# A change to a kernel

A Trainium2 kernel in Tile for eight cores. Each change is traced through the code before it is run; then its result is given, and at the end why.

## The inputs

From the reference program:

~~~python
kernel_name = 'mk_decoder_preln_d1_seqx_r4_a5c9f9'
~~~

The reference program's inputs, by name, type and shape, before any split over the cores:

~~~text
x: bfloat16 [16, 256, 256]
ctx_1024: bfloat16 [16, 256, 256]
L0_attn_w_qkv: bfloat16 [256, 768]
L0_attn_w_out: bfloat16 [256, 256]
L0_attn_b_out: bfloat16 [256]
L0_xattn_ln_media_w: bfloat16 [256]
L0_xattn_ln_media_b: bfloat16 [256]
L0_xattn_ln_lat_w: bfloat16 [256]
L0_xattn_ln_lat_b: bfloat16 [256]
L0_xattn_Wq: bfloat16 [256, 512]
L0_xattn_Wk: bfloat16 [256, 512]
L0_xattn_Wv: bfloat16 [256, 512]
L0_xattn_Wout: bfloat16 [512, 256]
L0_ffn_Wm: bfloat16 [256, 256]
L0_ffn_bm: bfloat16 [256]
L0_ffn_expert_emb: bfloat16 [32, 16]
L0_ffn_W1: bfloat16 [16, 32, 128]
L0_ffn_b1: bfloat16 [16, 128]
L0_ffn_W2: bfloat16 [16, 128, 32]
L0_ffn_b2: bfloat16 [16, 32]
L0_ffn_Wo: bfloat16 [256, 256]
L0_ffn_bo: bfloat16 [256]
~~~

## The kernel

This version passes the check below. Parts that the changes do not touch are left out, as marked.

~~~python
import contextlib
import itertools
import numpy as np
from concourse import bass, mybir
from concourse.kernels.custom_comms.operand import DstId, remote_transfer
from concourse.libnrt import (
    TRN2_NUM_CORES_PER_NODE as NODE,
    PhysicalAddress,
    get_dma_mask_from_physical,
    logical_to_physical_core_id,
)
BF = mybir.dt.bfloat16
F32 = mybir.dt.float32
ALU = mybir.AluOpType
ACTF = mybir.ActivationFunctionType
AX = mybir.AxisListType
EPS = 1e-5
RMAX = 1.0e18
RMIN = 1.0e-18
BIG = 1.0e9
def input_shard_spec():
    sh = (("core_a", "core_b", "hbm"), None, None)
    return {"x": sh, "ctx_1024": sh}
# ... lines 24 to 58 left out
def kernel(tc, ins, outs):
# ... lines 60 to 64 left out
    with contextlib.ExitStack() as es:
        pool = lambda n, b, **k: es.enter_context(tc.tile_pool(name=n, bufs=b, **k))
# ... lines 67 to 71 left out
        def ps(g, shape, dt=F32):
            t = mmp.tile([128, 512], F32, name=f"mm{g}", tag=f"mm{g}")
            ap = t[:]
            if dt == BF:
                ap = ap.bitcast(BF)
            n = int(np.prod(shape[1:]))
            ap = ap[:, 0:n]
            if len(shape) == 3:
                ap = ap.rearrange("p (a b) -> p a b", a=shape[1])
            elif len(shape) == 4:
                ap = ap.rearrange("p (a b c) -> p a b c", a=shape[1], b=shape[2])
            return ap
        HM = 12
        def ring(pat, **k):
            return wp.tile([128, 1024], BF, name="hm", tag="hm", bufs=HM)[:].rearrange(pat, **k)
        def bg():
            return big.tile([128, 2, 512], F32, name="bgt", tag="bgt")
        def mm(out, l, r, start=True, stop=True):
            nc.tensor.matmul(out, l, r, start=start, stop=stop)
        def wload(name, src, shape, q=None):
            t = cp.tile(shape, BF, name=name)
            (q or nc.sync).dma_start(out=t[:], in_=src)
            return t
        cf = cp.tile([128, 88], F32, name="cf")
        rt = cp.tile([128, 2, 256], F32, name="rt")
        x_sb = [wload("x0", ins["x"][0].rearrange("(p j) d -> p j d", j=2), [128, 2, 256])]
        nc.scalar.dma_start(out=cf[:], in_=cf_d[:])
        wqkv = cp.tile([128, 2, 768], BF, name="wqkv")
# ... lines 100 to 105 left out
        nhalf = cp.tile([128, 2], F32, name="nhalf")
        nc.gpsimd.memset(nhalf[:], -0.5)
        warm = cp.tile([128, 2], F32, name="warm")
        nc.scalar.activation(warm[:], nhalf[:], ACTF.Exp)
        zero = cp.tile([128, 512], BF, name="zero")
        nc.vector.memset(zero[:].bitcast(F32), 0.0)
        vec = cp.tile([128, 128], BF, name="vec")
# ... lines 113 to 123 left out
        sa = cp.tile([128, 536], F32, name="sa")
        selA = sa[:, 0:512].bitcast(BF).rearrange("p (h m) -> p h m", h=8)
        selG = sa[:, 524:536].bitcast(BF)
        w1 = cp.tile([128, 2, 16, 128], BF, name="w1")
        w1m = cp.tile([128, 6, 128], BF, name="w1m")
        w2 = cp.tile([128, 6, 3, 32], BF, name="w2")
        b1r = cp.tile([128, 128], BF, name="b1r")
        embD = cp.tile([128, 64], BF, name="embD")
        b2bd = cp.tile([128, 2, 128], BF, name="b2bd")
        def load_ffn():
            for t in (embD[:], b2bd[:].rearrange("p c o -> p (c o)"), w1m[:].rearrange("p b i -> p (b i)")):
                nc.gpsimd.memset(t.bitcast(F32), 0.0)
            nc.gpsimd.memset(w2[:, 4:6, 2, :], 0.0)
            for a in range(4):
                nc.sync.dma_start(out=embD[32 * a:32 * a + 32, 16 * a:16 * a + 16], in_=ins["L0_ffn_expert_emb"][:, :])
            for a in range(2):
                nc.sync.dma_start(out=w1[32 * a:32 * a + 32, a], in_=ins["L0_ffn_W1"].rearrange("e d i -> d e i"))
            for a in range(3):
                n = min(6, 16 - 6 * a)
                nc.sync.dma_start(out=w2[:, 0:n, a, :], in_=ins["L0_ffn_W2"][6 * a:6 * a + n].rearrange("b i o -> i b o"))
            nc.sync.dma_start(out=sa[:], in_=sa_d[:])
            nc.sync.dma_start(out=b1r[96:112], in_=ins["L0_ffn_b1"][:, :])
            for a in range(3):
                n = min(6, 16 - 6 * a)
                nc.sync.dma_start(out=w1m[32 * a:32 * a + 32, 0:n], in_=ins["L0_ffn_W1"][6 * a:6 * a + n].rearrange("b d i -> d b i"))
            for h in range(8):
                nc.sync.dma_start(out=b2bd[16 * h:16 * h + 16, h // 4, 32 * (h % 4):32 * (h % 4) + 32], in_=ins["L0_ffn_b2"][:, :])
            nc.sync.dma_start(out=bo[:], in_=ins["L0_ffn_bo"][:].partition_broadcast(128))
        wo = cp.tile([128, 2, 256], BF, name="wo")
        bo = cp.tile([128, 256], BF, name="bo")
        va_ = [cp.tile([128, 2, 16, 17], BF, name=f"va{b}") for b in range(2)]
        xv_ = [cp.tile([128, 4, 8, 65], BF, name=f"xv{b}") for b in range(2)]
        RC = cp.tile([128, 2, 2, 24], F32, name="RC")
        ones = cp.tile([128, 1], BF, name="ones")
        ones_r = cp.tile([1, 128], BF, name="ones_r")
        vecT = cp.tile([128, 26], F32, name="vecT")
        b2T = cp.tile([128, 2, 128], BF, name="b2T")
        b2wo = cp.tile([128, 256], BF, name="b2wo")
# ... lines 162 to 164 left out
        def setup_x():
            pv = ps(0, [128, 128], BF)
            nc.tensor.transpose(pv, vec[:], ident)
            nc.vector.tensor_copy(vecT[:], pv[:, 0:26])
        def setup_ffn():
            nc.sync.dma_start(out=wo[:], in_=ins["L0_ffn_Wo"].rearrange("(c p) n -> p c n", p=128))
            for b in range(6):
                nc.gpsimd.tensor_scalar(w1m[96:112, b, :], b1r[96:112], sa[96:112, 512 + b:513 + b], sa[96:112, 518 + b:519 + b], op0=ALU.mult, op1=ALU.add)
        def setup_b2():
            pb = ps(1, [128, 2, 128], BF)
            for c in range(2):
                nc.tensor.transpose(pb[:, c], b2bd[:, c], ident)
            nc.vector.tensor_copy(b2T[:], pb)
            pw = ps(1, [128, 256])
            for c in range(2):
                mm(pw, b2T[:, c], wo[:, c, :], c == 0, c == 1)
            nc.vector.tensor_copy(b2wo[:], pw)
        def set_ones():
            for v in va_:
                nc.gpsimd.memset(v[:, :, :, 16:17], 1.0)
            for v in xv_:
                nc.gpsimd.memset(v[:, :, :, 64:65], 1.0)
            nc.gpsimd.memset(ones[:], 1.0)
            nc.gpsimd.memset(ones_r[:], 1.0)
        gs = cp.tile([24, 512], BF, name="gs")
        gd = nc.dram_tensor("groups", [24, 512], BF, kind="Internal")
        od = nc.dram_tensor("onehots", [96, 512], BF, kind="Internal")
        hmask = [ring("p (h t) -> p h t", h=4) for _ in range(2)]
        def set_hmask():
            for h in range(8):
                nc.gpsimd.tensor_copy(hmask[h // 4][:, h % 4], cf[:, 80 + h:81 + h].to_broadcast([128, 256]))
        def warm_up(n):
            t = ps(1, [128, 512])
            for _ in range(n):
                mm(t, zero[:, 0:128], zero[:])
        def stats(src, j, mv):
            st = wp.tile([128, 6], F32, name="st", tag="st", bufs=16)
            nc.vector.bn_stats(st[:], src)
            nc.vector.bn_aggr(mv[:, j, :], st[:])
        def ln_factor(mv, tag, double=False):
            ve = wp.tile([128, 2], F32, name="ve", tag="ve" + tag)
            nc.vector.tensor_scalar(ve[:], mv[:, :, 1], 1.0 + EPS if double else 1.0, EPS * EPS if double else EPS, op0=ALU.mult, op1=ALU.add)
            rs = wp.tile([128, 2], F32, name="rs", tag="rs" + tag)
            nc.gpsimd.tensor_tensor(rs[:], ve[:], nhalf[:, 0:2], op=ALU.pow)
            return mv, rs
        def ln_stats(src, tag, factor=True):
            mv = wp.tile([128, 2, 2], F32, name="mv", tag="mv" + tag)
            for j in range(2):
                stats(src[:, j, :], j, mv)
            return ln_factor(mv, tag) if factor else mv
        def ln_apply(b, src, st):
            mv, rs = st
            xn = wp.tile([128, 2, 256], BF, name="xn", tag="xn", bufs=6)
            for j in range(2):
                nc.vector.tensor_scalar(xn[:, j, :], src[:, j, :], mv[:, j, 0:1], rs[:, j:j + 1], op0=ALU.subtract, op1=ALU.mult)
            pt = ps(b, [128, 2, 256], BF)
            for c in range(2):
                for j in range(2):
                    nc.tensor.transpose(pt[:, c, 128 * j:128 * j + 128], xn[:, j, 128 * c:128 * c + 128], ident)
            return pt
        def run(*gens):
            for g in gens:
                for _ in g:
                    pass
        S = [dict() for _ in range(2)]
        def attn_norm(b):
            pt = ln_apply(b, x_sb[b][:], S[b]["st"])
            xnT = wp.tile([128, 2, 256], BF, name="xnT", tag="xnT")
            nc.scalar.copy(xnT[:], pt)
            S[b].update(xnT=xnT, qk=cp.tile([128, 2, 2, 256], BF, name=f"qk{b}"), qT=cp.tile([128, 2, 8, 256], BF, name=f"qT{b}"))
        def attn_qk(b, c2):
            xnT = S[b]["xnT"]
            if (b, c2) == (0, 0):
                t = bg()
                parts = [(slice(0, 2), t[:])]
                outs_ = [t[:, i] for i in range(2)]
            else:
                parts = [(slice(i, i + 1), ps(b, [128, 1, 512])) for i in range(2)]
                outs_ = [p[1][:, 0] for p in parts]
            for i, t in enumerate(outs_):
                o = 256 * i + 128 * c2
                for c in range(2):
                    mm(t[:, 0:256], wqkv[:, c, o:o + 128], xnT[:, c, :], c == 0, c == 1)
                for c in range(2):
                    mm(t[:, 256:512], wr[:, c, o:o + 128], xnT[:, c, :], c == 0, c == 1)
                S[b]["qkp", c2] = parts
                yield
        def attn_rope(b, c2):
            qk, qT = S[b]["qk"], S[b]["qT"]
            t1 = wp.tile([128, 2, 256], BF, name="t1", tag="t1")
            t2 = wp.tile([128, 2, 256], BF, name="t2", tag="t2")
            for sl, t in S[b]["qkp", c2]:
                n = sl.stop - sl.start
                nc.vector.tensor_tensor(t1[:, sl], t[:, :, 0:256], rt[:, 0].unsqueeze(1).to_broadcast([128, n, 256]), op=ALU.mult)
                nc.vector.tensor_tensor(t2[:, sl], t[:, :, 256:512], rt[:, 1].unsqueeze(1).to_broadcast([128, n, 256]), op=ALU.mult)
            nc.vector.tensor_tensor(qk[:, c2], t1[:], t2[:], op=ALU.add)
            for i in range(2):
                nc.vector.tensor_tensor(qT[:, c2, 4 * i:4 * i + 4], qk[:, c2, 0].unsqueeze(1).to_broadcast([128, 4, 256]), hmask[i], op=ALU.mult)
        def attn_v(b):
            xnT = S[b]["xnT"]
            pvv = ps(b, [128, 2, 256])
            for j in range(2):
                for c in range(2):
                    mm(pvv[:, j], xnT[:, c, 128 * j:128 * j + 128], wqkv[:, c, 512:768], c == 0, c == 1)
            (nc.scalar.copy if b else nc.vector.tensor_copy)(va_[b][:, :, :, 0:16], pvv.rearrange("p j (h d) -> p j h d", d=16))
        def new_P():
            return wp.tile([128, 8192], BF, name="P", tag="P")
        def attn_scores(b):
            P = S[b]["P"] = new_P()
            qT, kT = S[b]["qT"], S[b]["qk"]
            for c in range(2):
                for r2 in range(2):
                    for kt in range(2):
                        t = bg()
                        for ri in range(2):
                            h = 4 * r2 + 2 * ri
                            mm(t[:, ri, :], kT[:, c, 1, 128 * kt:128 * kt + 128], qT[:, c, h:h + 2].rearrange("p h t -> p (h t)"))
                        o = 4096 * kt + 2048 * c + 1024 * r2
                        nc.scalar.activation(P[:, o:o + 1024], t[:].rearrange("p r q -> p (r q)"), ACTF.Exp, scale=0.25)
                        yield
        def safe_block(b, s_ps, n, scale, dsts):
            nm = wp.tile([128, 1], F32, name="snm", tag="snm")
            nc.vector.tensor_reduce(nm[:], s_ps, axis=AX.X, op=ALU.max, negate=True)
            nc.vector.tensor_scalar(nm[:], nm[:], scale, None, op0=ALU.mult)
            e = wp.tile([128, 512], BF, name="sex", tag="sex", bufs=1)
            nc.scalar.activation(e[:, 0:n], s_ps, ACTF.Exp, bias=nm[:], scale=scale)
            pt = ps(b, [128, n], BF)
            for k in range(n // 128):
                nc.tensor.transpose(pt[:, 128 * k:128 * k + 128], e[:, 128 * k:128 * k + 128], ident)
            nc.vector.tensor_copy(dsts, pt.rearrange("p (k q) -> p k q", q=128))
        def attn_scores_safe(b):
            P = S[b]["P"] = new_P()
            qT, kT = S[b]["qT"], S[b]["qk"]
            Pv = P[:].rearrange("p (k h q) -> p k h q", k=2, h=16)
            for j in range(2):
                for h in range(16):
                    c = h // 8
                    sp = ps(b, [128, 256])
                    mm(sp, qT[:, c, h % 8, 128 * j:128 * j + 128], kT[:, c, 1, :])
                    safe_block(b, sp, 256, 0.25, Pv[:, :, h, 128 * j:128 * j + 128])
        def attn_out(b):
            s = S[b]
            va = va_[b]
            Pv = s["P"][:].rearrange("p (k h q) -> p k h q", k=2, h=16)
            x1 = s["x1"] = rp.tile([128, 2, 256], F32, name="x1", tag="x1")
            os_, oTs = [], []
            for j in range(2):
                po = ps(b, [128, 16, 17])
                for c in range(2):
                    for h in range(8 * c, 8 * c + 8):
                        for kt in range(2):
                            mm(po[:, h, :], Pv[:, kt, h, 128 * j:128 * j + 128], va[:, kt, h, :], kt == 0, kt == 1)
                    if c == 0:
                        yield
                rc = RC[:, b, j, 0:16]
                nc.vector.reciprocal(rc, po[:, :, 16])
                o = wp.tile([128, 16, 16], BF, name="o", tag=f"o{b}")
                nc.vector.tensor_tensor(o[:], po[:, :, 0:16], rc.unsqueeze(2).to_broadcast([128, 16, 16]), op=ALU.mult)
                os_.append(o)
                yield
            for j in range(2):
                pt2 = ps(b, [128, 2, 128], BF)
                for c in range(2):
                    nc.tensor.transpose(pt2[:, c, :], os_[j][:].rearrange("p h d -> p (h d)")[:, 128 * c:128 * c + 128], ident)
                oT = wp.tile([128, 2, 128], BF, name="oT", tag=f"oT{b}")
                nc.vector.tensor_copy(oT[:], pt2)
                oTs.append(oT)
                yield
            mv = s["zmv"] = wp.tile([128, 2, 2], F32, name="mv", tag="mvz")
            for j in range(2):
                py = ps(b, [128, 256])
                mm(py, ones_r[:], bout[:], True, False)
                for c in range(2):
                    mm(py, oTs[j][:, c, :], wout[:, c, :], False, c == 1)
                nc.vector.tensor_tensor(x1[:, j, :], py, x_sb[b][:, j, :], op=ALU.add)
                stats(x1[:, j, :], j, mv)
                yield
        def x_ctx(b, g):
            kv, xk, xv = S[b]["kv"], S[b]["xk"], S[b]["xv"]
            pt = ln_apply(g, c_sb[b][:], S[b]["cst"])
            yield
            for c in range(2):
                nc.vector.tensor_scalar(kv[:, c, 0:256], pt[:, c, :], vecT[:, 0 + c:1 + c], vecT[:, 2 + c:3 + c], op0=ALU.mult, op1=ALU.add)
            yield
            t = bg()
            tk = t[:].rearrange("p a (m t) -> p (a m) t", m=2)
            for m in range(4):
                for c in range(2):
                    mm(tk[:, m], wk[:, c, 128 * m:128 * m + 128], kv[:, c, 0:256], c == 0, c == 1)
            nc.scalar.copy(xk[:, :, 0:256], tk)
            yield
            t = bg()
            for kt in range(2):
                for c in range(2):
                    mm(t[:, kt], kv[:, c, 128 * kt:128 * kt + 128], wv[:, c, :], c == 0, c == 1)
            nc.scalar.copy(xv[:, 0:2, :, 0:64], t[:].rearrange("p k (h d) -> p k h d", d=64))
        def x_k(b, half, m2, g=None, act=False):
            kv, xk = S[b]["kv"], S[b]["xk"]
            pk = ps(b if g is None else g, [128, 2, 256])
            for mi in range(2):
                m = 2 * m2 + mi
                for c in range(2):
                    mm(pk[:, mi, :], wk[:, c, 128 * m:128 * m + 128], kv[:, c, 256 * half:256 * half + 256], c == 0, c == 1)
            (nc.scalar.copy if act else nc.vector.tensor_copy)(xk[:, 2 * m2:2 * m2 + 2, 256 * half:256 * half + 256], pk)
        def x_v(b, half, g=None, act=False):
            kv, xv = S[b]["kv"], S[b]["xv"]
            for k2 in range(2):
                kt = 2 * half + k2
                pvv = ps(b if g is None else g, [128, 512])
                for c in range(2):
                    mm(pvv, kv[:, c, 128 * kt:128 * kt + 128], wv[:, c, :], c == 0, c == 1)
                (nc.scalar.copy if act else nc.vector.tensor_copy)(xv[:, kt, :, 0:64], pvv.rearrange("p (h d) -> p h d", d=64))
                yield
        def x_norm(b):
            s = S[b]
            st = ln_factor(s["zmv"], "z", True)
            yield
            pt = ln_apply(b, s["x1"][:], st)
            yield
            for c in range(2):
                nc.vector.tensor_scalar(s["kv"][:, c, 256:512], pt[:, c, :], vecT[:, 4 + c:5 + c], vecT[:, 6 + c:7 + c], op0=ALU.mult, op1=ALU.add)
            s["xq"] = ring("p (m t) -> p m t", m=4)
            yield
        def x_q(b, m2):
            kv, xq = S[b]["kv"], S[b]["xq"]
            pk = ps(b, [128, 2, 256])
            for mi in range(2):
                m = 2 * m2 + mi
                for c in range(2):
                    mm(pk[:, mi, :], wq[:, c, 128 * m:128 * m + 128], kv[:, c, 256:512], c == 0, c == 1)
            (nc.scalar.copy if b == m2 == 0 else nc.vector.tensor_copy)(xq[:, 2 * m2:2 * m2 + 2, :], pk)
        def x_scores(b, k2, m2):
            s = S[b]
            xk, xq = s["xk"], s["xq"]
            Pv = s["P"][:].rearrange("p (h k q) -> p h k q", h=8, k=4)
            for c in (2 * m2, 2 * m2 + 1):
                t = bg()
                for ki in range(2):
                    kt = 2 * k2 + ki
                    for r in range(2):
                        mm(t[:, r, 256 * ki:256 * ki + 256], xk[64 * r:64 * r + 64, c, 128 * kt:128 * kt + 128], xq[64 * r:64 * r + 64, c, :])
                nc.scalar.activation(Pv[:, 2 * c:2 * c + 2, 2 * k2:2 * k2 + 2, :].rearrange("p r k q -> p r (k q)"), t[:], ACTF.Exp, scale=0.125)
                yield
        def x_scores_safe(b):
            s = S[b]
            xk, xq = s["xk"], s["xq"]
            Pv = s["P"][:].rearrange("p (h k q) -> p h k q", h=8, k=4)
            for j in range(2):
                for h in range(8):
                    rows = slice(64 * (h % 2), 64 * (h % 2) + 64)
                    sp = ps(b, [128, 512])
                    mm(sp, xq[rows, h // 2, 128 * j:128 * j + 128], xk[rows, h // 2, :])
                    safe_block(b, sp, 512, 0.125, Pv[:, h, :, 128 * j:128 * j + 128])
        def x_out(b):
            s = S[b]
            xv, x1 = s["xv"], s["x1"]
            Pv = s["P"][:].rearrange("p (h k q) -> p h k q", h=8, k=4)
            x2 = s["x2"]
            o2 = [wp.tile([128, 8, 64], BF, name="xo", tag=f"xo{b}") for _ in range(2)]
            for hh in range(2):
                for j in range(2):
                    po = ps(b, [128, 4, 65])
                    for h4 in range(4):
                        h = 4 * hh + h4
                        for kt in range(4):
                            mm(po[:, h4, :], Pv[:, h, kt, 128 * j:128 * j + 128], xv[:, kt, h, :], kt == 0, kt == 3)
                        if h4 == 1:
                            yield
                    rc = RC[:, b, j, 16 + 4 * hh:20 + 4 * hh]
                    nc.vector.reciprocal(rc, po[:, :, 64])
                    nc.vector.tensor_tensor(o2[j][:, 4 * hh:4 * hh + 4, :], po[:, :, 0:64], rc.unsqueeze(2).to_broadcast([128, 4, 64]), op=ALU.mult)
                    yield
            oTs = []
            for j in range(2):
                pt2 = ps(b, [128, 4, 128], BF)
                for c in range(4):
                    nc.tensor.transpose(pt2[:, c, :], o2[j][:].rearrange("p h d -> p (h d)")[:, 128 * c:128 * c + 128], ident)
                oT = wp.tile([128, 4, 128], BF, name="xoT", tag=f"xoT{b}")
                nc.vector.tensor_copy(oT[:], pt2)
                oTs.append(oT)
                yield
            mv = s["fmv"] = wp.tile([128, 2, 2], F32, name="mv", tag="mvf")
            for j in range(2):
                py = ps(b, [128, 256])
                for c in range(4):
                    mm(py, oTs[j][:, c, :], wo2[:, c, :], c == 0, c == 3)
                nc.vector.tensor_tensor(x2[:, j, :], py, x1[:, j, :], op=ALU.add)
                stats(x2[:, j, :], j, mv)
                yield
        def bad_flag():
            rcf = RC[:].rearrange("p b j h -> p (b j h)")
            fx = wp.tile([128, 2], F32, name="fmx", tag="fmx")
            nc.vector.tensor_reduce(fx[:, 0:1], rcf, axis=AX.X, op=ALU.max)
            nc.vector.tensor_reduce(fx[:, 1:2], rcf, axis=AX.X, op=ALU.min)
            g1 = wp.tile([128, 1], F32, name="fg1", tag="fg1")
            nc.vector.tensor_scalar(g1[:], fx[:, 0:1], RMAX, None, op0=ALU.is_le)
            nc.vector.scalar_tensor_tensor(good[:], fx[:, 1:2].to_broadcast([128, 32]), RMIN, g1[:].to_broadcast([128, 32]), op0=ALU.is_ge, op1=ALU.mult)
            with tc.collective(replica_groups=[list(range(8))], shared_outs=[goods[:]], sems=1) as cc:
                inc = cc.remote_dma_broadcast_einops(goods[:], good[:], remote_sem=cc.sems[0], repeat="R p f -> S p R f")
                cc.wait_inc(cc.sems[0], inc, acquire=[goods[:]])
        def bad_sum():
            pf = ps(0, [128, 256])
            mm(pf[0:1, :], ones[:], goods[:].rearrange("p r f -> p (r f)"))
            ft = wp.tile([1, 1], F32, name="fft", tag="fft")
            nc.vector.tensor_reduce(ft[:], pf[0:1, :], axis=AX.X, op=ALU.add)
            nc.vector.tensor_scalar(fl[:], ft[:], 128.0 * 256 - 0.5, None, op0=ALU.is_lt)
        def rexp(x, tmp):
            nc.scalar.activation(x, x, ACTF.Tanh, scale=0.5)
            nc.vector.tensor_scalar(tmp, x, -1.0, 1.0, op0=ALU.mult, op1=ALU.add)
            nc.vector.reciprocal(tmp, tmp)
            nc.vector.scalar_tensor_tensor(x, x, 1.0, tmp, op0=ALU.add, op1=ALU.mult)
        def ffn_pre(b):
            s = S[b]
            st = ln_factor(s["fmv"], "f")
            yield
            pt = ln_apply(b, s["x2"][:], st)
            fT = wp.tile([128, 2, 256], BF, name="fT", tag="fT")
            nc.vector.tensor_copy(fT[:], pt)
            yield
            ph = ps(b, [128, 2, 256])
            for c2 in range(2):
                for c in range(2):
                    mm(ph[:, c2], wm[:, c, 128 * c2:128 * c2 + 128], fT[:, c, :], c == 0, c == 1)
            for c2 in range(2):
                nc.vector.tensor_scalar(s["hT"][:, c2, :], ph[:, c2], vecT[:, 8 + c2:9 + c2], None, op0=ALU.add)
            yield
        def new_R(bs):
            R = new_P()
            for i, b in enumerate(bs):
                S[b]["t4"] = R[:, 4096 * i:4096 * i + 2048].rearrange("p (h t) -> p h t", h=8)
                S[b]["ohT"] = R[:, 4096 * i + 2048:4096 * i + 2816].rearrange("p (k t) -> p k t", k=3)
                nc.gpsimd.memset(R[96:128, 4096 * i:4096 * i + 2048].bitcast(F32), float(np.array([0x3F803F80], np.uint32).view(np.float32)[0]))
        def ffn_route(b):
            s = S[b]
            hT, t4 = s["hT"], s["t4"]
            pl = ps(1, [128, 16, 16])
            for j in range(2):
                for c in range(2):
                    mm(pl[:, 8 * j + 4 * c:8 * j + 4 * c + 4, :].rearrange("p h e -> p (h e)"), hT[:, c, 128 * j:128 * j + 128], embD[:])
            t4v = t4.rearrange("p (c hp) t -> p hp c t", c=2)
            for hp in range(2 if b == 0 else 0, 4):
                for a in range(3):
                    nc.sync.dma_start(out=t4v[32 * a:32 * a + 32, hp], in_=hT[32 * hp:32 * hp + 32])
            B3 = [128, 16, 16]
            f32 = lambda n, shape: wp.tile(shape, F32, name=n, tag=n, bufs=1)
            L, Lm, E = (f32(n, B3) for n in ("L", "Lm", "E"))
            N, D, tp, tq = (f32(n, [128, 16, 8]) for n in ("N", "D", "tp", "tq"))
            mx, w, d, sm = f32("mx", [128, 2, 16]), f32("w", [128, 2, 16]), f32("d12", [128, 16]), f32("sm", [128, 16])
            U, W = (wp.tile([128, 2, 16, 16], BF, name=n, tag=n, bufs=1) for n in "UW")
            wide = lambda a: a.unsqueeze(2).to_broadcast(B3)
            nc.vector.tensor_tensor(L[:], pl, cf[:, 64:80].unsqueeze(1).to_broadcast(B3), op=ALU.add)
            nc.vector.tensor_reduce(mx[:, 0], L[:], axis=AX.X, op=ALU.max)
            nc.gpsimd.tensor_tensor(E[:], L[:], wide(mx[:, 0]), op=ALU.subtract)
            nc.vector.tensor_tensor(U[:, 0], L[:], wide(mx[:, 0]), op=ALU.is_equal)
            nc.vector.scalar_tensor_tensor(Lm[:], U[:, 0], -3.0e38, L[:], op0=ALU.mult, op1=ALU.add)
            nc.vector.tensor_reduce(mx[:, 1], Lm[:], axis=AX.X, op=ALU.max)
            nc.vector.tensor_tensor(d[:], mx[:, 1], mx[:, 0], op=ALU.subtract)
            nc.vector.tensor_tensor(U[:, 1], Lm[:], wide(mx[:, 1]), op=ALU.is_equal)
            s["U"] = U
            yield
            nc.scalar.activation(E[:], E[:], ACTF.Tanh, scale=0.5)
            g = nc.vector
            g.tensor_tensor(tp[:], E[:, :, 0:8], E[:, :, 8:16], op=ALU.mult)
            g.tensor_tensor(tq[:], E[:, :, 0:8], E[:, :, 8:16], op=ALU.add)
            g.tensor_scalar(N[:], tp[:], -1.0, 1.0, op0=ALU.mult, op1=ALU.add)
            g.scalar_tensor_tensor(D[:], tp[:], 1.0, tq[:], op0=ALU.add, op1=ALU.subtract)
            for m in (4, 2, 1):
                lo, hi = slice(0, m), slice(m, 2 * m)
                g.tensor_tensor(tp[:, :, lo], N[:, :, lo], D[:, :, hi], op=ALU.mult)
                g.tensor_tensor(tq[:, :, lo], N[:, :, hi], D[:, :, lo], op=ALU.mult)
                g.tensor_tensor(N[:, :, lo], tp[:, :, lo], tq[:, :, lo], op=ALU.add)
                g.tensor_tensor(D[:, :, lo], D[:, :, lo], D[:, :, hi], op=ALU.mult)
            rexp(d[:], w[:, 1])
            nc.vector.reciprocal(sm[:], N[:, :, 0])
            nc.vector.scalar_tensor_tensor(w[:, 0], D[:, :, 0], 0.5, sm[:], op0=ALU.mult, op1=ALU.mult)
            nc.vector.tensor_tensor(w[:, 1], w[:, 0], d[:], op=ALU.mult)
            for k in range(2):
                nc.vector.tensor_tensor(W[:, k], U[:, k], wide(w[:, k]), op=ALU.mult)
            nc.vector.tensor_tensor(s["wd"][:], W[:, 0], W[:, 1], op=ALU.add)
            Ww = W[:].rearrange("p k h e -> p (k h) e")
            nc.vector.tensor_reduce(s["wa"][:, :, 0:2], Ww[:, :, 0:12].rearrange("p h (a b) -> p h a b", b=6), axis=AX.X, op=ALU.add)
            nc.vector.tensor_reduce(s["wa"][:, :, 2], Ww[:, :, 12:16], axis=AX.X, op=ALU.add)
            yield
        def ffn_turn(b):
            U, ohT = S[b]["U"], S[b]["ohT"]
            pu = ps(1, [128, 2, 256], BF)
            for k in range(2):
                for j in range(2):
                    nc.tensor.transpose(pu[:, k, 128 * j:128 * j + 128], U[:, k, 8 * j:8 * j + 8].rearrange("p h e -> p (h e)"), ident)
            nc.vector.tensor_copy(ohT[:, 0:2], pu)
        def ffn_turn_w(b):
            wd, ohT = S[b]["wd"], S[b]["ohT"]
            pu = ps(1, [128, 256], BF)
            for j in range(2):
                nc.tensor.transpose(pu[:, 128 * j:128 * j + 128], wd[:, 8 * j:8 * j + 8].rearrange("p h e -> p (h e)"), ident)
            nc.vector.tensor_copy(ohT[:, 2], pu)
        def ffn_dense(b):
            s = S[b]
            hT, wd, cmb = s["hT"], s["wd"], s["cmb"]
            acc = wp.tile([128, 2, 4, 32], BF, name="acc", tag="acc", bufs=1)
            for g in range(4):
                y = [ps(b, [128, 4, 4, 32]) for _ in range(2)]
                for ei in range(4):
                    e = 4 * g + ei
                    t = bg()
                    for r in range(2):
                        mm(t[:, r, :], w1[:, r, e, :], hT[:].rearrange("p c t -> p (c t)"))
                    hm = ring("p (r c t) -> p r c t", r=2, c=2)
                    nc.scalar.activation(hm.rearrange("p r c t -> p r (c t)"), t[:], ACTF.Gelu, bias=vecT[:, 10 + e:11 + e])
                    for r in range(2):
                        for j in range(2):
                            for c in range(2):
                                mm(y[r][:, 2 * j + c, ei, :], hm[:, r, c, 128 * j:128 * j + 128], w2[:, e % 6, e // 6, :])
                    yield
                Ym = wp.tile([128, 2, 4, 4, 32], BF, name="Ym", tag="Ym")
                for r in range(2):
                    wv_ = wd[:].rearrange("p (jc hp) e -> p jc hp e", hp=4)[:, :, r, 4 * g:4 * g + 4]
                    nc.vector.tensor_tensor(Ym[:, r], y[r], wv_.unsqueeze(3).to_broadcast([128, 4, 4, 32]), op=ALU.mult)
                y1 = wp.tile([128, 2, 4, 2, 32], BF, name="y1", tag="y1")
                Yv, yv = Ym[:].rearrange("p r g e o -> p (r g) e o"), y1[:].rearrange("p r g e o -> p (r g) e o")
                q = nc.gpsimd if g else nc.vector
                q.tensor_tensor(yv, Yv[:, :, 0:2], Yv[:, :, 2:4], op=ALU.add)
                av = acc[:].rearrange("p r g o -> p (r g) o")
                if g == 0:
                    q.tensor_tensor(av, yv[:, :, 0], yv[:, :, 1], op=ALU.add)
                    continue
                y2 = wp.tile([128, 2, 4, 32], BF, name="y2", tag="y2", bufs=1)
                q.tensor_tensor(y2[:].rearrange("p r g o -> p (r g) o"), yv[:, :, 0], yv[:, :, 1], op=ALU.add)
                if g < 3:
                    q.tensor_tensor(acc[:], acc[:], y2[:], op=ALU.add)
                else:
                    q.tensor_tensor(cmb[:, :, 0:2, :].rearrange("p g r o -> p r g o"), acc[:], y2[:], op=ALU.add)
        def add_bo(b):
            for j in range(2):
                nc.gpsimd.tensor_tensor(S[b]["x2"][:, j, :], S[b]["x2"][:, j, :], bo[:], op=ALU.add)
        def ffn_mask_far():
            oh = S[1]["ohT"][:, 0:2].rearrange("p k t -> p (k t)")
            pg = ps(1, [128, 512])
            mm(pg[0:24], selG, oh)
            nc.vector.tensor_copy(gs[:], pg[0:24])
            nc.sync.dma_start(out=od[:, :], in_=oh[32:128])
            nc.sync.dma_start(out=gd[:, :], in_=gs[:])
            for i, m in enumerate(M):
                nc.gpsimd.memset(m[96:128].rearrange("p h n -> p (h n)").bitcast(F32), 0.0)
                for a in range(3):
                    nc.sync.dma_start(out=m[32 * a:32 * a + 32], in_=gd[8 * a + 2 * i + 2:8 * a + 2 * i + 4, :].unsqueeze(0).to_broadcast([32, 2, 512]))
                nc.sync.dma_start(out=m[96:112], in_=od[32 * i:32 * i + 32, :].rearrange("(h e) n -> e h n", e=16))
        def ffn_mask(b, p, far=False):
            X = wp.tile([128, 2, 2, 256], BF, name="X", tag="X", bufs=3)
# ... lines 614 to 634 left out
        BB = (0, 4, 5, 1, 2, 3)
        def ffn_mid(b, p, X, bb):
            hm = ring("p (r n) -> p r n", r=2)
            t = bg()
            for hi in range(2):
                mm(t[:, hi, :], w1m[:, bb, :], X[:, hi].rearrange("p k t -> p (k t)"))
            nc.scalar.activation(hm, t[:], ACTF.Gelu)
            return hm
        def ffn_out(b, p, hm):
            wa, cmb = S[b]["wa"], S[b]["cmb"]
            Ym = wp.tile([128, 2, 2, 2, 96], BF, name="Ym", tag="Ym")
# ... lines 646 to 660 left out
            y1 = wp.tile([128, 2, 2, 96], BF, name="y1", tag="y1")
            nc.vector.tensor_tensor(y1[:], Ym[:, :, 0], Ym[:, :, 1], op=ALU.add)
            y2 = wp.tile([128, 2, 2, 32], BF, name="y2m", tag="y2m")
# ... lines 664 to 667 left out
        def ffn_out_half(b, p, hm):
            Ym = wp.tile([128, 2, 2, 2, 96], BF, name="Ym", tag="Ym")
# ... lines 670 to 681 left out
        def ffn_out_end(b, p, hm):
            Ym = wp.tile([128, 2, 2, 2, 96], BF, name="Ym", tag="Ym")
# ... lines 684 to 692 left out
            y1 = wp.tile([128, 2, 2, 96], BF, name="y1", tag="y1")
            nc.vector.tensor_tensor(y1[:], Ym[:, :, 0], Ym[:, :, 1], op=ALU.add)
            y2 = wp.tile([128, 2, 2, 32], BF, name="y2m", tag="y2m")
# ... lines 696 to 698 left out
        def half_mm(py, hm, t, k, h, bb, start, stop):
            o_ = 256 * h + 128 * k
            w = 64 if bb > 3 else 96
            mm(py[:, k, h, 0:w], hm[:, t, o_:o_ + 128], w2[:, bb].rearrange("p a o -> p (a o)")[:, 0:w], start, stop)
        def half_weigh(b, p, t, py, Ym):
            j = p - 4
            wa = S[b]["wa"][:].rearrange("p (k j h) a -> p k j h a", k=2, j=2)
            nc.vector.tensor_tensor(Ym[:, t].rearrange("p k h (a o) -> p k (h a) o", o=32), py.rearrange("p k h (a o) -> p k (h a) o", o=32), wa[:, :, j, 4 + 2 * t:6 + 2 * t, :].rearrange("p k h a -> p k (h a)").unsqueeze(3).to_broadcast([128, 2, 6, 32]), op=ALU.mult)
        def half_sum(b, p, t, py, Ym):
            half_weigh(b, p, t, py, Ym)
            j, cmb = p - 4, S[b]["cmb"]
            q = nc.vector if t else nc.gpsimd
            y1 = wp.tile([128, 2, 96], BF, name="y1h", tag="y1h")
            q.tensor_tensor(y1[:], Ym[:, t, 0], Ym[:, t, 1], op=ALU.add)
            y2 = wp.tile([128, 2, 32], BF, name="y2h", tag="y2h")
            q.tensor_tensor(y2[:], y1[:, :, 0:32], y1[:, :, 32:64], op=ALU.add)
            q.tensor_tensor(cmb[:, 2 * j + 1, 2 * t:2 * t + 2, :], y2[:], y1[:, :, 64:96], op=ALU.add)
        def ffn_weigh(b, p, hi, py, Ym):
            nc.vector.tensor_tensor(Ym[:, hi].rearrange("p k j (a o) -> p (k j) a o", o=32), py.rearrange("p k j (a o) -> p (k j) a o", o=32), S[b]["wa"][:].rearrange("p (kj h) a -> p h kj a", h=8)[:, 2 * p + hi].unsqueeze(3).to_broadcast([128, 4, 3, 32]), op=ALU.mult)
        def ffn_masked(seq, X, done, mid={}, far=False):
            rows = {3: (0, 1), 4: (0,), 5: (1,)}
            out, late, end = iter(()), None, iter(())
            for i, (b, p) in enumerate(seq):
                if not X:
                    X.append(ffn_mask(b, p))
                hm = {}
                last = i == len(seq) - 1 and p > 3
                own = ffn_out_end(b, p, hm)
                for n, bb in enumerate(BB):
                    hm[bb] = ffn_mid(b, p, X[0], bb)
                    if n == 1 and i + 1 < len(seq) and len(X) < 2:
                        X.append(ffn_mask(*seq[i + 1], far=far and seq[i + 1][0] == 1 and seq[i + 1][1] > 0))
                    go(out, end)
                    if last and n < 3:
                        go(out)
                    if last and n == 2:
                        end = done(late[0], rows[late[1]])
                    if last and n > 3:
                        go(own, own)
                if late and late[1] in rows and not last:
                    end = done(late[0], rows[late[1]])
                out, late = own if last else (ffn_out_half if p > 3 else ffn_out)(b, p, hm), (b, p)
                X.pop(0)
                for f in mid.get(i, ()):
                    f()
            run(end)
            end = done(late[0], rows[late[1]])
            if late[0]:
                go(end)
            run(out, end)
        def ffn_tail(b, js):
            s = S[b]
            cmb, ohT, x2, ot = s["cmb"], s["ohT"], s["x2"], s["ot"]
            cTs, pfs = {}, {}
            def start(j):
                pfs[j] = ps(0, [128, 256])
                mm(pfs[j], ohT[:, 2, 128 * j:128 * j + 128], b2wo[:], True, False)
            def turn(j, c):
                if c == 0:
                    pcs[j] = ps(b if len(js) > 1 else 0, [128, 2, 128], BF)
                    cTs[j] = wp.tile([128, 2, 128], BF, name="cT", tag="cT", bufs=4)
                nc.tensor.transpose(pcs[j][:, c, :], cmb[:, 2 * j + c].rearrange("p h o -> p (h o)"), ident)
                nc.vector.tensor_copy(cTs[j][:, c, :], pcs[j][:, c, :])
            def add(j, c):
                mm(pfs[j], cTs[j][:, c, :], wo[:, c, :], False, c == 1)
            pcs = {}
            if b:
                for j in js:
                    start(j)
                if len(js) == 1:
                    turn(j, 0)
                    add(j, 0)
                yield
            for j in js:
                for c in range(len(js) == 1 and b, 2):
                    turn(j, c)
                yield
            for j in js:
                if not b:
                    start(j)
                for c in range(len(js) == 1 and b, 2):
                    add(j, c)
                nc.vector.tensor_tensor(ot[:, j, :], pfs[j], x2[:, j, :], op=ALU.add)
                yield
        again = nc.dram_tensor("again", [2, 7, 128, 512], BF, kind="Internal")
        good = cp.tile([128, 32], BF, name="good")
        fl = cp.tile([1, 1], mybir.dt.int32, name="ffl")
        goods = cp.tile([128, 8, 32], BF, name="goods")
        outv = outs[0].rearrange("(r b) (p j) d -> b j p r d", b=2, j=2)
        def arms():
            for arm in tc.SwitchCoreId([mybir.EngineType.Pool, mybir.EngineType.SP], n=2 * NODE):
                phys = [logical_to_physical_core_id(arm.logical % NODE - arm.logical % 8 + r, arm.node_id_4 & 1, trn_type="TRN2") for r in range(8)]
                rank = arm.logical % 8
                assert phys[rank] == arm.pa.phys
                yield rank, phys, [get_dma_mask_from_physical(p, phys[0]) for p in phys]
        def to_root(cc, rank, phys, masks, sem, src, dst):
            pa = PhysicalAddress.from_phys(phys[0])
            cc.remote_dma_fused([remote_transfer(
                dst_ids=[DstId(rid=pa.rid, pnc=pa.pnc)], dma_engine_mask=masks[rank], remote_sem=sem.sem, src=src, dst=dst)])
        def gather(cc, b, js):
            ot = S[b]["ot"]
            for j in js:
                (nc.scalar if b else nc.sync).dma_start(out=outv[b, j, :, 0, :], in_=ot[:, j])
            for rank, phys, masks in arms():
                if rank:
                    for j in js:
                        to_root(cc, rank, phys, masks, cc.sems[2 * b + j], ot[:, j], every[:, b, rank - 1, j])
                else:
                    if b == 0:
                        cc.wait_entry_barrier(synchronizes=[every, again[:]])
                    n = sum(bin(m).count("1") for m in masks[1:])
                    for j in js:
                        cc.wait_inc(cc.sems[2 * b + j], n, acquire=[every[:, b, :, j]])
                        nc.sync.dma_start(out=outv[b, j, :, 1:8, :], in_=every[:, b, :, j])
        def gather_again(cc):
            for b in range(2):
                for j in range(2):
                    nc.sync.dma_start(out=outv[b, j, :, 0, :], in_=S[b]["ot"][:, j])
            for rank, phys, masks in arms():
                if rank:
                    for b in range(2):
                        to_root(cc, rank, phys, masks, cc.sems[4], S[b]["ot"][:].rearrange("p j d -> p (j d)"), again[b, rank - 1])
                else:
                    cc.wait_inc(cc.sems[4], 2 * sum(bin(m).count("1") for m in masks[1:]), acquire=[again[:]])
                    for b in range(2):
                        nc.sync.dma_start(out=outs[0].rearrange("(r b) (p j) d -> b r p (j d)", b=2, j=2)[b, 1:8], in_=again[b])
        for b in range(2):
            S[b].update(
                ot=cp.tile([128, 2, 256], BF, name=f"ot{b}"),
                x2=cp.tile([128, 2, 256], F32, name=f"x2_{b}"),
                kv=cp.tile([128, 2, 512], BF, name=f"kv{b}"),
                xk=cp.tile([128, 4, 512], BF, name=f"xk{b}"),
                xv=xv_[b],
                hT=cp.tile([128, 2, 256], BF, name=f"hT{b}"),
                wd=cp.tile([128, 16, 16], BF, name=f"wd{b}"),
                wa=cp.tile([128, 32, 3], F32, name=f"wa{b}"),
                cmb=cp.tile([128, 4, 4, 32], BF, name=f"cmb{b}"),
            )
        M = [rt[:].bitcast(BF)] + [S[b]['kv'][:] for b in range(2)]
        A, X, O, Z, V, U, F, Q = ({} for _ in range(8))
        for b in range(2):
            A[b], O[b], Z[b], U[b], F[b] = attn_scores(b), attn_out(b), x_norm(b), x_out(b), ffn_pre(b)
            X[b] = itertools.chain(*(x_scores(b, k2, m2) for m2 in range(2) for k2 in range(2)))
            V[b] = x_v(b, 1)
            for c in range(2):
                Q[b, c] = attn_qk(b, c)
        def go(*steps):
            for g in steps:
                next(g, None)
        set_ones()
        with tc.manual_schedule():
            warm_up(10)
            for b in range(2):
                S[b]["st"] = ln_stats(x_sb[b][:], "a")
            set_hmask()
            attn_norm(0)
            go(Q[0, 0], Q[0, 0])
            attn_norm(1)
            go(Q[0, 1], Q[0, 1])
            S[0]["cst"] = ln_stats(c_sb[0][:], "c0", False)
            attn_rope(0, 0)
            go(Q[1, 0], Q[1, 0])
            go(A[0], A[0])
            attn_rope(0, 1)
            go(A[0], A[0])
            attn_rope(1, 0)
            S[0]["cst"] = ln_factor(S[0]["cst"], "c0")
            for a in range(2):
                nc.gpsimd.memset(w1[:, a].rearrange("p e i -> p (e i)").bitcast(F32), 0.0)
        run(A[0])
        attn_v(0)
        run(Q[1, 1])
        go(O[0], O[0])
        attn_rope(1, 1)
        run(A[1])
        attn_v(1)
        setup_x()
        C = [x_ctx(0, 1), x_ctx(1, 0)]
        run(O[0])
        go(C[0], C[0])
        with tc.manual_schedule(engines={mybir.EngineType.DVE, mybir.EngineType.PE, mybir.EngineType.Activation}):
            go(Z[0])
            S[1]["cst"] = ln_stats(c_sb[1][:], "c1")
            run(C[0])
            run(Z[0])
            S[0]["P"] = new_P()
            x_q(0, 0)
            x_k(0, 1, 0)
            go(X[0], X[0], C[1], C[1])
        go(X[0], X[0])
        run(O[1])
        with tc.manual_schedule(engines={mybir.EngineType.DVE, mybir.EngineType.PE, mybir.EngineType.Activation}):
            x_q(0, 1)
            x_k(0, 1, 1)
            go(Z[1], X[0], X[0], C[1], Z[1], X[0])
            run(Z[1])
            S[1]["P"] = new_P()
            x_q(1, 0)
            go(X[0], C[1])
        run(V[0])
        with tc.manual_schedule(engines={mybir.EngineType.DVE, mybir.EngineType.PE, mybir.EngineType.Activation}):
            x_k(1, 1, 0)
            go(X[1])
            x_q(1, 1)
            go(X[1], U[0], U[0])
            x_k(1, 1, 1)
            go(X[1], U[0], U[0], X[1], U[0], U[0], X[1], U[0], U[0], X[1], U[0], U[0], X[1], U[0], U[0], X[1])
        run(U[0], X[1])
        run(F[0])
        load_ffn()
        new_R([0, 1])
        D = ffn_dense(0)
        go(D)
        run(V[1])
        R = [ffn_route(b) for b in range(2)]
        run(R[0], U[1])
        ffn_turn(0)
        go(F[1])
        X0 = [ffn_mask(0, 1)]
        run(F[1])
        go(*[D] * 4)
        go(R[1])
        ffn_turn(1)
        go(*[D] * 3)
        X0.append(ffn_mask(0, 3))
        ffn_mask_far()
        run(R[1])
        run(D)
        for b in range(2):
            add_bo(b)
        setup_ffn()
        bad_flag()
        every = new_P()[:, 0:7168].rearrange("p (b r j d) -> p b r j d", b=2, r=7, j=2)
        with tc.collective(replica_groups=[list(range(8))], shared_outs=[every, again[:]], sems=5) as cc:
            def done(b, js):
                yield from ffn_tail(b, js)
                gather(cc, b, js)
            ffn_masked([(0, 1), (0, 3), (1, 0), (1, 1), (1, 4), (1, 5)], X0, done, {1: [setup_b2, lambda: ffn_turn_w(0)], 2: [lambda: ffn_turn_w(1)], 3: [bad_sum]}, far=True)
            bad = nc.values_load(fl[:], min_val=0, max_val=1, skip_runtime_bounds_check_because="the flag is a comparison's result")
            with tc.If(bad != 0, preferred_fallthrough_block=False):
                for b in range(2):
                    attn_scores_safe(b)
                    run(attn_out(b), x_norm(b))
                    S[b]["P"] = new_P()
                    for m2 in range(2):
                        x_q(b, m2)
                        x_k(b, 1, m2)
                    x_scores_safe(b)
                    run(x_v(b, 1), x_out(b), ffn_pre(b))
                    add_bo(b)
                    new_R([b])
                    run(ffn_route(b))
                    ffn_turn(b)
                    ffn_turn_w(b)
                    if b == 0:
                        run(ffn_dense(0))
                    ffn_masked([(b, p) for p in range(4) if b or p % 2], [], ffn_tail)
                gather_again(cc)
~~~

## The check

Each version is built for the chip and then run in the instruction-level simulator with its race detector on. The run must end, and the outputs must be finite and agree with the reference within bounds. A version can fail by a data race, a semaphore race, a deadlock, NaN or inf, wrong values, a read of memory that it has not written, or a refusal by the build. The simulator fills memory that was never written with NaN and refuses most reads of bytes that still belong to an earlier tile. Tile gives a tile its slot at its first write; tiles of one tag take their slots in the order in which the code first writes them, while other ready work may be reordered; a deadlock over slots is found when the kernel is built.

## Change 1, to the kernel above

~~~diff
--- before.py
+++ after.py
@@ -373,6 +373,7 @@
                 pvv = ps(b if g is None else g, [128, 512])
                 for c in range(2):
                     mm(pvv, kv[:, c, 128 * kt:128 * kt + 128], wv[:, c, :], c == 0, c == 1)
+                yield
                 (nc.scalar.copy if act else nc.vector.tensor_copy)(xv[:, kt, :, 0:64], pvv.rearrange("p (h d) -> p h d", d=64))
                 yield
         def x_norm(b):
@@ -890,21 +891,19 @@
         with tc.manual_schedule(engines={mybir.EngineType.DVE, mybir.EngineType.PE, mybir.EngineType.Activation}):
             x_q(0, 1)
             x_k(0, 1, 1)
-            go(Z[1], X[0], X[0], C[1], Z[1], X[0])
+            go(Z[1], X[0], X[0], V[0], C[1], Z[1], V[0], X[0], V[0])
             run(Z[1])
             S[1]["P"] = new_P()
+            run(V[0])
             x_q(1, 0)
-            go(X[0], C[1])
-        run(V[0])
-        with tc.manual_schedule(engines={mybir.EngineType.DVE, mybir.EngineType.PE, mybir.EngineType.Activation}):
+            go(X[0], C[1], U[0], U[0], X[1], U[0], U[0])
             x_k(1, 1, 0)
-            go(X[1])
+            go(X[1], U[0], U[0], X[1], U[0], U[0])
             x_q(1, 1)
-            go(X[1], U[0], U[0])
+            go(X[1], U[0], U[0], X[1], U[0], U[0])
             x_k(1, 1, 1)
-            go(X[1], U[0], U[0], X[1], U[0], U[0], X[1], U[0], U[0], X[1], U[0], U[0], X[1], U[0], U[0], X[1])
-        run(U[0], X[1])
-        run(F[0])
+            go(F[0], X[1], X[1], F[0], X[1], F[0])
+        run(X[1], F[0])
         load_ffn()
         new_R([0, 1])
         D = ffn_dense(0)
~~~

### Trace

1. The diff, hunk by hunk.
 - Hunk 1 (`x_v`): one bare `yield` between the two matmuls into `pvv` (tag `mm0` or `mm1`) and the copy into `xv[:, kt, :, 0:64]`. Each `kt` takes two steps instead of one.
 - Hunk 2, first line: `V[0]` is taken in three single steps among `Z[1]`, `X[0]`, `C[1]`. The rest is `run(V[0])`, placed before `x_q(1, 0)`.
 - Hunk 2, middle: two manual blocks become one. `U[0]` and `X[1]` steps are interleaved with `x_k(1, 1, 0)`, `x_q(1, 1)`, `x_k(1, 1, 1)`.
 - Hunk 2, end: `F[0]` moves inside the block. `run(U[0], X[1])` and `run(F[0])` become `run(X[1], F[0])`. Touched, among others: tags `mm0`, `mm1`, `bgt`, `P`, `xn`, `fT`. No shape, index or semaphore call changes.

2. Generator lengths.
 - `x_v(b, 1)`: `k2` = 0, 1 with two yields each, so 4 steps.
 - `X[b]`: four `x_scores` of two yields, 8 steps, in the order (k2, m2) = (0,0), (1,0), (0,1), (1,1).
 - `U[b]`: 2×2 passes of two yields (8), two for `oTs`, two for `py`: 12.
 - `Z[b]`: 3. `F[b]`: 3. `C[1]`: 3 yields and a tail that writes `xv[:, 0:2]`.

3. `V[0]` by hand. The first step allocates `ps(0)` and runs the matmuls for `kt = 2`; the second copies to `xv[:, 2]`; the third runs the matmuls for `kt = 3`; `run(V[0])` copies to `xv[:, 3]`. Source `kv[0][:, c, 256:512]` was written by `run(Z[0])` in the earlier block. Is a half-finished `pvv` overtaken in `mm0`? Between steps one and two come `C[1]` (third step: `bg()` and `nc.scalar.copy(xk...)`) and `Z[1]` (second step: `ln_apply(b, ...)` with b = 1, so `mm1`). Between step three and the final copy stand only the third step of `Z[1]`, which reads its `pt`, and `new_P()`, which writes nothing. No `mm0` tile is first written while a `pvv` waits, so even one slot would serve. That question is closed.

4. `mm1` over the same stretch. `Z[1]` step two writes `pt` through the transposes; step three reads it in `nc.vector.tensor_scalar(s["kv"][:, c, 256:512], pt[:, c, :], ...)`. Between them are a `V[0]` copy, an `X[0]` step (`bg`) and a `V[0]` matmul pair (`mm0`). No new `mm1` tile appears, and the next is in `x_q(1, 0)`, after `run(Z[1])`.

5. `X[0]` count. The first block takes two, the line `go(X[0], X[0])` two, the changed line 2 + 1, and `go(X[0], C[1], ...)` one: 8. Steps 5 and 6 need `xq[:, 2:4]` from `x_q(0, 1)`, and 7 and 8 also need `xk[:, 2:4, 256:512]` from `x_k(0, 1, 1)`; both calls head the block. All eight exps into `S[0]["P"]` precede the first `U[0]`.

6. Does `U[0]` read any part of `xv[0]` too early? `po` uses `xv[:, kt, h, :]` for `kt` 0 to 3. `run(C[0])` wrote kt 0 and 1, `V[0]` wrote 2 and 3 and is run out before `x_q(1, 0)`, and column 64 comes from `set_ones()`. Every writer is traced ahead of the reader, so Tile has a producer to wait for.

7. `U[0]` count: 4 on the `C[1]` line, 4 after `x_k(1, 1, 0)`, 4 after `x_q(1, 1)`: 12. Dropping `run(U[0])` loses no instruction, since nothing follows the twelfth yield. Each pair `U[0], U[0]` begins and ends one `po` (first h4 = 0, 1, then 2, 3 and the multiply). An `X[1]` step uses `bg`, and `x_q(1, ...)` and `x_k(1, ...)` use `mm1`, so `mm0` is never held across a competing write.

8. `X[1]` by hand.
 - Step 1 is (k2=0, m2=0, c=0). It needs `xq[:, 0]` from `x_q(1, 0)`, `xk[:, 0, 0:256]` from the third step of `C[1]`, and `S[1]["P"]`, assigned after `run(Z[1])`. All are earlier.
 - Steps 2 and 3 follow `x_k(1, 1, 0)`. Step 3 is (1, 0, c=0) and needs `xk[:, 0, 256:512]`, which that call writes.
 - Steps 4 and 5 follow `x_q(1, 1)`. Step 5 is (0, 1, c=2) and needs `xq[:, 2]`: written.
 - Steps 6, 7, 8 follow `x_k(1, 1, 1)`. Step 7 is (1, 1, c=2) and needs `xk[:, 2, 256:512]`: written.
 The total is 1+2+2+3 = 8, so `U[1]` later finds a full `P`.

9. The `P` tag. First writes stay in the order `A[0]`, `A[1]`, `X[0]`, `X[1]`, then the memset of `new_R`. `X[1]` step 1 may need the slot of `A[1]`, whose last readers are in `run(O[1])`, before the block. The next `P` may need the slot read by `U[0]`, whose twelve steps now lie wholly before `new_R([0, 1])`. No slot waits on an instruction behind it in the fixed order.

10. `F[0]` inside the block. Its first step reads `s["fmv"]`, a dictionary entry made at the eleventh step of `U[0]`; the twelfth fills j = 1. Both are traced before the first `F[0]`, so there is neither a missing key nor an unwritten half. Step two uses `ps(0)` for `pt` and copies it to `fT` within the step; step three takes another `ps(0)` and writes `hT` within the step. `X[1]` steps between use `bg`. `vecT` comes from `setup_x()`.

11. Could the fixed order close a cycle through GpSimd? `ln_factor` does `ve` on VectorE, `rs` by `nc.gpsimd.tensor_tensor(..., op=ALU.pow)`, and `ln_apply` then reads `rs` on VectorE. GpSimd is not in `engines=`, and this `pow` waits only for `ve`, traced before it. The VectorE read waits for `rs`, also before it. Every edge points forward in the traced order, as it already does for `Z[0]` and `Z[1]` in such blocks.

12. Operands and banks. GpSimd gets only SBUF operands here, as the Trainium skill's PSUM page requires, since it cannot touch PSUM. That page's collision rule concerns two engines on one bank and quadrant; the delayed `pvv` copy keeps its own tile, and Tile orders same-bank pairs of engines within a tile. The group `c == 0, c == 1` is finished before the new `yield`, so no accumulation is split.

13. Other users of `x_v`: `run(V[1])` and `run(x_v(b, 1), ...)` exhaust the generator, so the extra yield is invisible. `hm` ring order is unchanged, with `xq` of b = 1 still made in `run(Z[1])`. `ffn_dense(0)` reads `hT` after `F[0]`, as needed.

14. Weighing. Counts end at 8, 12, 4 and 3 with each producer traced before its reader. The riskiest new access is the copy out of `pvv` after the added `yield`; `run(V[0])` before `x_q(1, 0)`, with no `mm0` write in between, closes it. The next is `F[0]` on `fmv`, closed by the twelfth `U[0]`. The slot counts in the left-out pool lines are a small remainder of doubt. The forecast is a pass.

Verdict before the run: it passes the check (chance of passing: 92 in 100).

### Result

The version passed the check.

## Why change 1 passed

A near version read memory that it had not written, or went out of bounds:

~~~text
concourse.bass_interp.WorkerFailure: Worker process crashed during simulation: 1 (exit code 1), 2 (exit code 1), 3 (exit code 1), 4 (exit code 1), 5 (exit code 1), 6 (exit code 1), 7 (exit code 1), 8 (exit code 1)
Worker 1 raised RuntimeError: Attempt to read data for sbuf tensor xv0_163 (id: 35) accessed memory that's partially uninitialized
(The other workers' errors are in this exception's `raised`, and on stderr.)
~~~

From that version to this one:

~~~diff
--- before.py
+++ after.py
@@ -892,8 +892,8 @@
             x_q(0, 1)
             x_k(0, 1, 1)
-            go(Z[1], X[0], X[0], V[0], C[1], Z[1], V[0], X[0])
+            go(Z[1], X[0], X[0], V[0], C[1], Z[1], V[0], X[0], V[0])
             run(Z[1])
             S[1]["P"] = new_P()
-            go(V[0])
+            run(V[0])
             x_q(1, 0)
             go(X[0], C[1], U[0], U[0], X[1], U[0], U[0])
~~~

The easiest thing to break was the new length of `x_v`. With the added `yield`, one `V[0]` has four steps: matmuls for `kt` = 2, copy to `xv[:, 2]`, matmuls for `kt` = 3, copy to `xv[:, 3]`. The changed line takes three and `run(V[0])` emits the fourth, before the first `U[0]`.

The near version took two steps in the long `go` and one more with `go(V[0])`, stopping after the second matmul pair. The `kt` = 3 copy was therefore not emitted. `set_ones()` had filled column 64 of that block, but columns 0:64 had no writer ahead of `U[0]` (the `x_v` in the `tc.If` comes later), while `x_out` reads `xv[:, kt, h, :]` for all four `kt`. That fits "xv0_163" being "partially uninitialized"; the message does not name the reader, likely a `po` matmul of `U[0]`. `run` exhausts the generator whatever its number of yields, so the last copy cannot be left behind.

The rule comes from the code: `go` advances one `next` per mention, so work after the last taken yield is never traced, and Tile cannot order a writer that was never emitted. The other counts hold: `X[0]` 8, `U[0]` 12, `X[1]` 8, `F[0]` 3.

On a chip. No chip run of this version is shown, and a pass in the simulator leaves that open.

The trace in hindsight. The forecast was right. Steps 3 and 6 decided it: `V[0]` has four steps, and `run(V[0])` emits the copy to `xv[:, 3]` before any `U[0]`. One step is false, without effect: step 7 says "Each pair `U[0], U[0]` begins and ends one `po`". That holds for the first four of the six pairs; the last two, after `x_q(1, 1)`, hold the two `pt2` turns and the two `py` products. Step 9 spoke of slots of tag `P`, and step 14 of slot counts, whose pool lines are left out; the pass settles that this order builds without a slot deadlock.

To carry over. When a `yield` is added to a generator that is advanced by counted `go` steps, recount its steps at every caller and check that the last one, here the copy to `xv[:, 3]`, is emitted before the first reader.
